# Spreading the down-weight transposes over two PSUM banks, and folding the gate/up scale into the y-scale step

A Trainium2 kernel in raw Bass, reviewed for correctness before it was run.

## The reference

~~~python
import numpy as np
import jax
import jax.numpy as jnp
def _softmax(x, axis=-1):
    return jax.nn.softmax(x, axis=axis)
def _gelu(x):
    return jax.nn.gelu(x, approximate=True)
def _silu(x):
    return jax.nn.silu(x)
def _sigmoid(x):
    return jax.nn.sigmoid(x)
def _layernorm(x, axis=-1, eps=1e-05):
    m = jnp.mean(x, axis=axis, keepdims=True)
    v = jnp.var(x, axis=axis, keepdims=True)
    return (x - m) / jnp.sqrt(v + eps)
def _scatter_add(tgt, idx, src, axis=0):
    return tgt.at[idx].add(src)
def _segment_sum(src, seg, n):
    return jax.ops.segment_sum(src, seg, n)
kernel_name = 'mk_adaln_ffn_d1_seqx_r8_feb0cd'
def setup_inputs(seed: int=0):
    np.random.seed(seed)
    _w = jnp.asarray
    def _rec_inputs():
        import jax
        import jax.numpy as jnp
        _rk = jax.random.key(seed)
        x = -0.0003929 + 0.9999 * jax.random.normal(jax.random.fold_in(_rk, 1), (64, 32, 512), jnp.float32)
        _lenS = 32 - jax.random.randint(jax.random.fold_in(_rk, 7), (64,), 0, max(1, 32 // 4) + 1, jnp.int32)
        _lenS2 = 32 - jax.random.randint(jax.random.fold_in(_rk, 8), (64,), 0, max(1, 32 // 4) + 1, jnp.int32)
        itok_B_8_3872 = jax.random.randint(jax.random.fold_in(_rk, 11), (64,), 8, 3873, jnp.int32)
        return (x, itok_B_8_3872)
    x, itok_B_8_3872 = _rec_inputs()
    def _L0_cond_setup():
        import math
        import jax, jax.numpy as jnp
        import numpy as np
        H, N, B, L = (32, 64, 16, 512)
        DT_MIN, DT_MAX = (0.001, 0.1)
        def _get_kernel(log_dt, C, log_A_real, A_imag, length):
            Cc = C[..., 0] + 1j * C[..., 1]
            dt = jnp.exp(log_dt)
            A = -jnp.exp(log_A_real) + 1j * A_imag
            dtA = A * dt[:, None]
            P = dtA[:, :, None] * jnp.arange(length, dtype=jnp.float32)
            Cs = Cc * (jnp.exp(dtA) - 1.0) / A
            K = 2.0 * jnp.einsum('hn,hnl->hl', Cs, jnp.exp(P)).real
            return K
        key = jax.random.key(seed)
        ks = jax.random.split(key, 6)
        u = jax.random.normal(ks[0], (B, H, L), dtype=jnp.float32)
        length = jax.random.randint(ks[1], (B,), 0, L)
        log_dt = jax.random.uniform(ks[2], (H,), dtype=jnp.float32) * (math.log(DT_MAX) - math.log(DT_MIN)) + math.log(DT_MIN)
        C = jax.random.normal(ks[3], (H, N, 2), dtype=jnp.float32)
        log_A_real = jnp.log(0.5 * jnp.ones((H, N), dtype=jnp.float32))
        A_imag = math.pi * jnp.broadcast_to(jnp.arange(N, dtype=jnp.float32), (H, N))
        D = jax.random.normal(ks[4], (H,), dtype=jnp.float32)
        return {'u': u, 'length': length, 'log_dt': log_dt, 'C': C, 'log_A_real': log_A_real, 'A_imag': A_imag, 'D': D}
    _L0_cond_all = _L0_cond_setup()
    _L0_cond_in = {k: v for k, v in _L0_cond_all.items() if k in ('log_dt', 'C', 'log_A_real', 'A_imag', 'D')}
    del _L0_cond_all
    def _L0_ffn_setup():
        import jax, jax.numpy as jnp
        import numpy as np
        import math
        SQRT7 = math.sqrt(7.0)
        EPS = 1e-05
        def int4_quant(x):
            beta = jnp.mean(jnp.abs(x), axis=-1, keepdims=True)
            x_q = jnp.clip(jnp.round(x * SQRT7 / (beta + EPS)), -8, 7)
            return x_q * (beta * SQRT7) / SQRT7
        def int8_quant(x):
            gamma = jnp.max(jnp.abs(x), axis=-1, keepdims=True)
            x_q = jnp.clip(jnp.round(x * 127.0 / (gamma + EPS)), -128, 127)
            return x_q * gamma / 127.0
        def bitlinear(x, w, scale):
            w_mean = jnp.mean(jnp.abs(w))
            w_q = jnp.clip(jnp.round(w / (w_mean + EPS)), -1.0, 1.0)
            w_eff = w_q * w_mean * scale
            return jnp.einsum('...i,oi->...o', x, w_eff)
        key = jax.random.key(seed)
        ks = jax.random.split(key, 4)
        H, I = (512, 1376)
        B, S = (2, 256)
        x = jax.random.normal(ks[0], (B, S, H), dtype=jnp.float32)
        w_gate = jax.random.uniform(ks[1], (I, H), jnp.float32, -1.0, 1.0) / np.sqrt(H)
        w_up = jax.random.uniform(ks[2], (I, H), jnp.float32, -1.0, 1.0) / np.sqrt(H)
        w_down = jax.random.uniform(ks[3], (H, I), jnp.float32, -1.0, 1.0) / np.sqrt(I)
        ones = jnp.ones((1,), jnp.float32)
        return {'x': x, 'w_gate': w_gate, 'w_up': w_up, 'w_down': w_down, 's_gate': ones, 's_up': ones, 's_down': ones}
    _L0_ffn_all = _L0_ffn_setup()
    _L0_ffn_in = {k: v for k, v in _L0_ffn_all.items() if k in ('w_gate', 'w_up', 'w_down', 's_gate', 's_up', 's_down')}
    del _L0_ffn_all
    return {'x': x, 'itok_B_8_3872': itok_B_8_3872, 'L0_cond_log_dt': _L0_cond_in['log_dt'], 'L0_cond_C': _L0_cond_in['C'], 'L0_cond_log_A_real': _L0_cond_in['log_A_real'], 'L0_cond_A_imag': _L0_cond_in['A_imag'], 'L0_cond_D': _L0_cond_in['D'], 'L0_ffn_w_gate': _L0_ffn_in['w_gate'], 'L0_ffn_w_up': _L0_ffn_in['w_up'], 'L0_ffn_w_down': _L0_ffn_in['w_down'], 'L0_ffn_s_gate': _L0_ffn_in['s_gate'], 'L0_ffn_s_up': _L0_ffn_in['s_up'], 'L0_ffn_s_down': _L0_ffn_in['s_down']}
def reference(x, itok_B_8_3872, L0_cond_log_dt, L0_cond_C, L0_cond_log_A_real, L0_cond_A_imag, L0_cond_D, L0_ffn_w_gate, L0_ffn_w_up, L0_ffn_w_down, L0_ffn_s_gate, L0_ffn_s_up, L0_ffn_s_down):
    import jax
    import jax.numpy as jnp
    def _L0_cond_ref(u, length, log_dt, C, log_A_real, A_imag, D):
        import math
        import jax, jax.numpy as jnp
        import numpy as np
        H, N, B, L = (32, 64, 16, 512)
        DT_MIN, DT_MAX = (0.001, 0.1)
        def _get_kernel(log_dt, C, log_A_real, A_imag, length):
            Cc = C[..., 0] + 1j * C[..., 1]
            dt = jnp.exp(log_dt)
            A = -jnp.exp(log_A_real) + 1j * A_imag
            dtA = A * dt[:, None]
            P = dtA[:, :, None] * jnp.arange(length, dtype=jnp.float32)
            Cs = Cc * (jnp.exp(dtA) - 1.0) / A
            K = 2.0 * jnp.einsum('hn,hnl->hl', Cs, jnp.exp(P)).real
            return K
        Bq, Hq, Lq = u.shape
        mask = (jnp.arange(Lq) < length[:, None]).astype(u.dtype)
        u_m = u * mask[:, None, :]
        kernel = _get_kernel(log_dt, C, log_A_real, A_imag, Lq)
        n = 2 * Lq
        k_f = jnp.fft.rfft(kernel, n=n)
        u_f = jnp.fft.rfft(u_m, n=n)
        y = jnp.fft.irfft(u_f * k_f, n=n)[..., :Lq]
        y = y + u_m * D[:, None]
        return y * mask[:, None, :]
    def _L0_ffn_ref(x, w_gate, w_up, w_down, s_gate, s_up, s_down):
        import jax, jax.numpy as jnp
        import numpy as np
        import math
        SQRT7 = math.sqrt(7.0)
        EPS = 1e-05
        def int4_quant(x):
            beta = jnp.mean(jnp.abs(x), axis=-1, keepdims=True)
            x_q = jnp.clip(jnp.round(x * SQRT7 / (beta + EPS)), -8, 7)
            return x_q * (beta * SQRT7) / SQRT7
        def int8_quant(x):
            gamma = jnp.max(jnp.abs(x), axis=-1, keepdims=True)
            x_q = jnp.clip(jnp.round(x * 127.0 / (gamma + EPS)), -128, 127)
            return x_q * gamma / 127.0
        def bitlinear(x, w, scale):
            w_mean = jnp.mean(jnp.abs(w))
            w_q = jnp.clip(jnp.round(w / (w_mean + EPS)), -1.0, 1.0)
            w_eff = w_q * w_mean * scale
            return jnp.einsum('...i,oi->...o', x, w_eff)
        xq = int4_quant(x)
        gate = bitlinear(xq, w_gate, s_gate)
        up = bitlinear(xq, w_up, s_up)
        gate = jnp.square(jax.nn.relu(gate))
        inter = int8_quant(up * gate)
        return bitlinear(inter, w_down, s_down)
    x = x + _L0_ffn_ref(_L0_cond_ref(x, itok_B_8_3872, L0_cond_log_dt, L0_cond_C, L0_cond_log_A_real, L0_cond_A_imag, L0_cond_D), L0_ffn_w_gate, L0_ffn_w_up, L0_ffn_w_down, L0_ffn_s_gate, L0_ffn_s_up, L0_ffn_s_down)
    return x
_drawn_inputs = setup_inputs
def setup_inputs(seed=0):
    import zlib
    import numpy as np
    out = dict(_drawn_inputs(seed))
    spreads = {'L0_cond_log_A_real': (-0.6931471824645996, 0.2)}
    factors = {}
    for name, (base, spread) in spreads.items():
        noise = np.random.default_rng([zlib.crc32(name.encode()), seed]).standard_normal(out[name].shape)
        drawn = base * np.exp(spread * noise) if base else spread * noise
        out[name] = jnp.asarray(drawn.astype(out[name].dtype))
    for name, factor in factors.items():
        out[name] = (out[name] * factor).astype(out[name].dtype)
    return out
~~~

## The kernel before

This version passed the check below.

Parts that the change does not touch are left out, as marked.

~~~python
from contextlib import ExitStack
import concourse.bass as bass
from concourse import mybir
P = 128
ALU = mybir.AluOpType
ACT = mybir.ActivationFunctionType
AX = mybir.AxisListType
BF16 = mybir.dt.bfloat16
F32 = mybir.dt.float32
I32 = mybir.dt.int32
ROUND = 1.5 * 2.0 ** 23
EPS = 1e-5
SQRT7 = 7.0 ** 0.5
LOG2E = 1.4426950408889634
LN2_HI, LN2_LO = 0.693145751953125, 1.42860677e-06
TWO_PI = (6.28125, 0.0019352436065673828, 6.3618434e-08)
HALF_PI = 1.5707963267948966
def adaln_ffn(nc, x, length, log_dt, C, log_A_real, A_imag, Dskip,
              w_gate, w_up, w_down, s_gate, s_up, s_down, out):
    B, H, L = x.shape
    N = log_A_real.shape[1]
    I = w_gate.shape[0]
    assert B * 2 == P and L == 4 * P and N * 2 == P and w_gate.shape[1] == L
    T = B * H // P
    KB = L // P
    IB = -(-I // P)
    IR = I - (IB - 1) * P
    HG = H // 2
    JB = 32
    JA = L // JB
    CH = [(0, 464), (464, 464), (928, I - 928)]
    NC = len(CH)
    IG = -(-IB // 2)
    SPLIT = 6
    IT_SPLIT = 6
    k_back = nc.dram_tensor("k_back", [H, L + P], F32, kind="Internal")
    with ExitStack() as ctx:
        def sb(name, shape, dt=F32):
            return ctx.enter_context(nc.sbuf_tensor(name, shape, dt))
        def psum(name):
            return ctx.enter_context(nc.psum_tensor(name, [P, 512], F32))
        def sem(name):
            return ctx.enter_context(nc.semaphore(name))
        gate_ps = [psum("gate_ps0"), psum("gate_ps1")]
        up_ps = [psum("up_ps0"), psum("up_ps1")]
        tr_act_ps = psum("tr_act_ps")
        tr_dve_ps = psum("tr_dve_ps")
        conv_ps = psum("conv_ps")
        down_ps = psum("down_ps")
        wt_ps = [up_ps[0], up_ps[1], gate_ps[0], gate_ps[1]]
        ident = sb("ident", [P, P])
        ident_bf = sb("ident_bf", [P, P], BF16)
        averaging = sb("averaging", [P, P])
        zeros = sb("zeros", [HG, P])
        round_col = sb("round_col", [P, 1])
        unround_col = sb("unround_col", [P, 1])
        steps = sb("steps", [P, L])
        par_in = sb("par_in", [HG, 5, 2, N])
        c_in = sb("c_in", [HG, 2, N, 2])
        ldt_in = sb("ldt_in", [HG, 2])
        par = sb("par", [P, 5, HG])
        ex = sb("ex", [P, 2, HG])
        ek = sb("ek", [P, 2 * HG])
        er = sb("er", [P, 2 * HG])
        eq = sb("eq", [P, 2 * HG])
        ei = sb("ei", [P, 2 * HG], I32)
        es = sb("es", [P, 2 * HG], I32)
        em = sb("em", [P, 2 * HG])
        avec = sb("avec", [P, 2, HG])
        inv_a2 = sb("inv_a2", [P, 3, HG])
        dta = sb("dta", [P, 2, 2, HG])
        tk = sb("tk", [P, 2 * HG])
        tr = sb("tr", [P, 2 * HG])
# ... lines 74 to 86 left out
        k_sb = sb("k_sb", [3 * 32, HG, JB])
        raw = [sb("raw_gate", [P, IB, L]), sb("raw_up", [P, IB, L]), sb("raw_down", [P, KB, I])]
        tern = [sb("tern_gate", [P, IB, L], BF16), sb("tern_up", [P, IB, L], BF16),
                sb("tern_down", [P, KB, I], BF16)]
        gate_t = sb("gate_t", [P, KB, I], BF16)
# ... lines 92 to 96 left out
        scl = sb("scl", [P, 3])
        wscale = sb("wscale", [P, 3])
        wscale_dn = sb("wscale_dn", [P, 1])
        len_i = sb("len_i", [P, 1], I32)
# ... lines 101 to 111 left out
        yscale = sb("yscale", [P, 1])
        beta = [sb(f"beta{p}", [P, 1]) for p in range(2)]
        gu_scale = [sb(f"gu_scale{p}", [P, 2]) for p in range(2)]
        q_t = [sb(f"q_t{p}", [P, KB, P], BF16) for p in range(2)]
        g2 = [sb(f"g2_{p}", [P, 512]) for p in range(2)]
# ... lines 117 to 148 left out
        k_summed = sem("k_summed")
        k_ready = sem("k_ready")
        w_summed = sem("w_summed")
        w_mean_ps = sem("w_mean_ps")
        winv_ready = sem("winv_ready")
        w_rounded = sem("w_rounded")
        w_tern = [sem(f"w_tern{m}") for m in range(2)]
        w_turned = sem("w_turned")
        w_copied = sem("w_copied")
        down_tern = [sem(f"down_tern{i}") for i in range(2)]
        down_turned = sem("down_turned")
        down_copied = sem("down_copied")
        xt_turned = sem("xt_turned")
        xt_copied = sem("xt_copied")
        conv_done = sem("conv_done")
        y_masked = sem("y_masked")
        y_summed = sem("y_summed")
        yscale_ready = sem("yscale_ready")
        y_rounded = sem("y_rounded")
        y_quant = sem("y_quant")
        q_turned = sem("q_turned")
        q_copied = sem("q_copied")
        gu_scale_ready = sem("gu_scale_ready")
        gu_done = sem("gu_done")
        relu_done = sem("relu_done")
        g2_ready = sem("g2_ready")
        inter_ready = sem("inter_ready")
        inter_quant = sem("inter_quant")
        it_turned = sem("it_turned")
        it_act_copied = sem("it_act_copied")
        it_dve_copied = sem("it_dve_copied")
        down_done = sem("down_done")
        out_ready = sem("out_ready")
        def wait(eng, s, v):
            if not isinstance(v, int) or v > 0:
                eng.wait_ge(s, v)
        def weight_part(m, i):
            first, n = (SPLIT * P, I) if m == 2 else (SPLIT, IB)
            cut = slice(0, first) if i == 0 else slice(first, n)
            return (slice(None), slice(None), cut) if m == 2 else (slice(None), cut, slice(None))
        def rows(t, tile, half):
            return t[:, bass.ds(2 * tile + half, 1), :].rearrange("b h s -> b (h s)")
        FIRST, LOOP0, LOOP1, LAST = -2, 2, T - 2, T
        def iterations(eng, body, last=LAST):
            for m in range(0, LOOP0):
# ... lines 194 to 199 left out
        PAR_LOADS, REST_LOADS = 5, 7
        K_EARLY = 4
        K_PARTS = [(0, 0, K_EARLY), (0, K_EARLY, HG), (1, 0, HG)]
        block = ctx.enter_context(nc.Block())
        @block.sync
        def _(sp):
# ... lines 206 to 214 left out
            def load_inner(m, w):
                full = w[0:(IB - 1) * P, :].rearrange("(c p) k -> p c k", p=P)
                sp.dma_start(raw[m][:, 0:SPLIT, :], full[:, 0:SPLIT, :]).then_inc(w_loaded[m][0], 16)
                sp.dma_start(raw[m][:, SPLIT:IB - 1, :], full[:, SPLIT:, :]).then_inc(w_loaded[m][1], 16)
                sp.dma_start(raw[m][0:IR, IB - 1, :], w[(IB - 1) * P:I, :]).then_inc(w_loaded[m][1], 16)
            load_inner(0, w_gate)
            load_inner(1, w_up)
# ... lines 222 to 224 left out
            for i in range(2):
                s = weight_part(2, i)
                sp.dma_start(raw[2][s], down_rows[s]).then_inc(w_loaded[2][i], 16)
            sp.wait_ge(zeros_ready, 1)
            for g in range(2):
# ... lines 230 to 266 left out
        def _(pool):
# ... lines 268 to 282 left out
            def weight_round(m, i):
                pool.wait_ge(winv_ready, m + 1)
                s = weight_part(m, i)
                nc.gpsimd.tensor_scalar(raw[m][s], raw[m][s], winv[:, m:m + 1], ROUND,
                                        ALU.mult, ALU.add).then_inc(w_rounded, 1)
            def weight_unround(m, i):
                pool.wait_ge(w_rounded, 5)
                s = weight_part(m, i)
                nc.gpsimd.tensor_scalar(tern[m][s], raw[m][s], 1.0, -ROUND,
                                        ALU.mult, ALU.add).then_inc(down_tern[i], 1)
            weight_round(0, 0)
            steps_done = [0]
# ... lines 295 to 304 left out
            step(tt(c2[:], w, both(par[:, 3:4]), ALU.mult))
            tt(cs[:, 0], c1[:, 0], c2[:, 1], ALU.subtract)
            step(tt(cs[:, 1], c1[:, 1], c2[:, 0], ALU.add))
            tt(c1[:], cs[:], both(avec[:, 0:1]), ALU.mult)
            step(tt(c2[:], cs[:], both(avec[:, 1:2]), ALU.mult))
            tt(cs[:, 0], c1[:, 0], c2[:, 1], ALU.add)
            step(tt(cs[:, 1], c1[:, 1], c2[:, 0], ALU.subtract))
            tt(cs[:], cs[:], both(inv_a2[:, 2:3]), ALU.mult).then_inc(cs_ready, 1)
            weight_round(0, 1)
# ... lines 314 to 318 left out
        def _(pe):
# ... lines 320 to 325 left out
            def mean(m):
                pe.wait_ge(w_summed, 2 * (m + 1))
                wait(pe, winv_ready, m)
                for i in range(2):
                    mm = pe.matmul(down_ps[:, m:m + 1], averaging[:], wsum[:, m, i:i + 1],
                                   start=(i == 0), stop=(i == 1))
                mm.then_inc(w_mean_ps, 1)
            def xt(n, j, p):
                pe.wait_ge(x_loaded[p], 32 * (j + 1))
                wait(pe, xt_copied, n)
                wait(pe, it_act_copied, n - 2)
                for i in range(KB):
                    mm = pe.transpose(tr_act_ps[:, i * P:(i + 1) * P], x_in[p][:, i * P:(i + 1) * P], ident[:])
                mm.then_inc(xt_turned, 1)
            def conv(n, j, p):
                pe.wait_ge(xt_copied, n + 1)
                pe.wait_ge(toep_loaded[p], 16 * (j + 1))
                wait(pe, y_masked, n)
                for i in range(KB):
                    for half in range(2):
                        mm = pe.matmul(conv_ps[half * B:(half + 1) * B, 0:L - i * P],
                                       x_t[:, i, half * B:(half + 1) * B], toep[p][:, half, i * P:L],
                                       start=(i == 0), stop=(i == KB - 1))
                mm.then_inc(conv_done, 1)
            def qt(n):
                pe.wait_ge(y_quant, n + 1)
                wait(pe, q_copied, n)
                wait(pe, it_dve_copied, n - 1)
                for i in range(KB):
                    mm = pe.transpose(tr_dve_ps[:, i * P // 2:(i + 1) * P // 2].bitcast(BF16),
                                      y_q[:, i * P:(i + 1) * P], ident_bf[:])
                mm.then_inc(q_turned, 1)
            def turn_inner(m, g0, groups):
                for g in groups:
                    k = g0 + g
                    pe.wait_ge(w_tern[m], 1 if 2 * g + 2 <= SPLIT else 2)
                    wait(pe, w_copied, k - 3)
                    bank = wt_ps[k % 4][:].bitcast(BF16).rearrange("p (k c) -> p k c", k=KB)
                    for c in range(2 * g, min(2 * g + 2, IB)):
                        r = P if c < IB - 1 else IR
                        o = (c - 2 * g) * P
                        for i in range(KB):
                            mm = pe.transpose(bank[:, i, o:o + r], tern[m][0:r, c, i * P:(i + 1) * P],
                                              ident_bf[0:r, 0:r])
                    mm.then_inc(w_turned, 1)
            def turn_down(g):
                pe.wait_ge(down_tern[0 if 2 * g + 2 <= SPLIT else 1], 1)
                wait(pe, down_copied, g)
                bank = down_ps[:].bitcast(BF16).rearrange("p (c o) -> p c o", c=2)
                for c in range(2 * g, min(2 * g + 2, IB)):
                    r = P if c < IB - 1 else IR
                    for i in range(KB):
                        mm = pe.transpose(bank[0:r, c - 2 * g, i * P:(i + 1) * P],
                                          tern[2][:, i, c * P:c * P + r], ident_bf[:])
                mm.then_inc(down_turned, 1)
            def keep_clock(n):
                for _ in range(n):
                    pe.matmul(conv_ps[:], ident_bf[:], steps[:, 0:L // 2].bitcast(BF16), start=True, stop=True)
            mean(0)
            pe.wait_ge(ident_ready, 1)
            pe.wait_ge(par_copied, 1)
            xt(0, 0, 0)
            mean(1)
            keep_clock(5)
            turn_inner(0, 0, range(3))
            pe.wait_ge(tables_ready, 1)
            def k_head(i, h):
                g = K_PARTS[i][0]
                one, rows_g = slice(g * N, g * N + 1), slice(g * N, (g + 1) * N)
                dst = tr_dve_ps[32 * i:32 * i + JA, h * JB:(h + 1) * JB]
                pe.matmul(dst, d_sel[one, :], d_row[one, h], start=True, stop=False)
# ... lines 397 to 408 left out
            keep_clock(2)
            conv(0, 0, 0)
            xt(1, 0, 1)
            turn_inner(1, IG, range(2, IG))
            conv(1, 0, 1)
            pe.wait_ge(k_ready, 3)
            qt(0)
            pe.wait_ge(w_copied, 2 * IG)
            def products(m, p, c):
                c0, cn = CH[c]
                bank = (NC * p + c) % 2
                pe.wait_ge(q_copied, m + 1)
                wait(pe, relu_done, NC * m + c - 1)
                wait(pe, inter_ready, NC * m + c - 1)
                for i in range(KB):
                    pe.matmul(gate_ps[bank][:, 0:cn], q_t[p][:, i, :], gate_t[:, i, c0:c0 + cn],
                              start=(i == 0), stop=(i == KB - 1))
                    mm = pe.matmul(up_ps[bank][:, 0:cn], q_t[p][:, i, :], up_t[:, i, c0:c0 + cn],
                                   start=(i == 0), stop=(i == KB - 1))
                mm.then_inc(gu_done, 1)
            def turn_inter(m, k):
                pe.wait_ge(inter_quant, m)
                pe.wait_ge(xt_copied, m + 2 if k is None else min(k + 2, T))
                for c in range(IT_SPLIT):
                    mm = pe.transpose(tr_act_ps[:, c * P // 2:(c + 1) * P // 2].bitcast(BF16),
                                      inter_q[:, c * P:(c + 1) * P], ident_bf[:])
                mm.then_inc(it_turned, 1)
                pe.wait_ge(q_copied, m + 1 if k is None else min(k + 1, T))
                for c in range(IT_SPLIT, IB):
                    r = P if c < IB - 1 else IR
                    o = (c - IT_SPLIT) * P // 2
                    mm = pe.transpose(tr_dve_ps[0:r, o:o + P // 2].bitcast(BF16),
                                      inter_q[:, c * P:c * P + r], ident_bf[:])
                mm.then_inc(it_turned, 1)
            def down(m, k):
                pe.wait_ge(it_act_copied, m)
                if k == 1:
                    pe.wait_ge(down_copied, IG)
                wait(pe, out_ready, m - 1)
                for c in range(IB):
                    if c == IT_SPLIT:
                        pe.wait_ge(it_dve_copied, m)
                    r = P if c < IB - 1 else IR
                    mm = pe.matmul(down_ps[:], i_t[0:r, c, :], down_t[0:r, c, :],
                                   start=(c == 0), stop=(c == IB - 1))
                mm.then_inc(down_done, 1)
            def body(m, j, p, k):
                if k is None or k < T:
                    products(m, p, 0)
                if k == 0:
                    mean(2)
                if k == 1:
                    turn_down(2)
                if k is None or k >= 1:
                    turn_inter(m, k)
                if k is None or k < T:
                    products(m, p, 1)
                    if k == 1:
                        turn_down(3)
                    products(m, p, 2)
                    if k == 1:
                        turn_down(4)
                if k is None or k < T - 2:
                    xt(m + 2, j + 1, p)
                if k == 0:
                    turn_down(0)
                    conv(2, 1, 0)
                if k == 1:
                    turn_down(5)
                if k is None or k >= 1:
                    down(m, k)
                if k is None or k < T - 1:
                    qt(m + 1)
                if k == 0:
                    turn_down(1)
                elif k is None or k < T - 2:
                    conv(m + 2, j + 1, p)
            iterations(pe, body)
        @block.scalar
        def _(act):
            def part(tensors, m, i):
                return tensors[m][weight_part(m, i)]
            def weight_sum(m, i):
                act.wait_ge(w_loaded[m][i], 16 if m == 2 or i == 0 else 32)
                nc.scalar.activation(part(tern, m, i), part(raw, m, i), ACT.Abs,
                                     accum_out=wsum[:, m, i:i + 1]).then_inc(w_summed, 1)
            def weight_tern(m, i):
                act.wait_ge(w_rounded, 2 * m + i + 1)
                nc.scalar.activation(part(tern, m, i), part(raw, m, i), ACT.Sign,
                                     bias=unround_col[:]).then_inc(w_tern[m], 1)
            def down_copy(g):
                act.wait_ge(down_turned, g + 1)
                c = 2 * g
                bank = down_ps[:].bitcast(BF16)
                if c < IB - 1:
                    dst, src = down_t[:, c:c + 2, :], bank.rearrange("p (c o) -> p c o", c=2)
                else:
                    dst, src = down_t[0:IR, c, :], bank[0:IR, 0:L]
                nc.scalar.activation(dst, src, ACT.Sign).then_inc(down_copied, 1)
            def xt_copy(n):
                act.wait_ge(xt_turned, n + 1)
                nc.scalar.copy(x_t[:].rearrange("p k t -> p (k t)"), tr_act_ps[:]).then_inc(xt_copied, 1)
            def y_sum(n, p):
                act.wait_ge(y_masked, n + 1)
                nc.scalar.activation(y_r[:], y[:], ACT.Abs, accum_out=ysum[p][:]).then_inc(y_summed, 1)
            def y_round(n):
                act.wait_ge(yscale_ready, n + 1)
                nc.scalar.activation(y_r[:], y[:], ACT.Identity, bias=round_col[:],
                                     scale=yscale[:]).then_inc(y_rounded, 1)
            for g in range(2):
                act.dma_start(ldt_in[:, g:g + 1],
                              log_dt[g * HG:(g + 1) * HG].rearrange("(h a) -> h a", a=1)).then_inc(par_loaded, 16)
            act.wait_ge(dve_consts, 1)
            weight_sum(0, 0)
            weight_sum(0, 1)
            weight_sum(1, 0)
            weight_sum(1, 1)
            weight_tern(0, 0)
            weight_tern(0, 1)
            xt_copy(0)
            weight_tern(1, 0)
            weight_tern(1, 1)
            weight_sum(2, 0)
            xt_copy(1)
            y_sum(0, 0)
            y_round(0)
            weight_sum(2, 1)
            def body(m, j, p, k):
                def relu_square(c):
                    cn = CH[c][1]
                    bank = (NC * p + c) % 2
                    act.wait_ge(gu_done, NC * m + c + 1)
                    wait(act, inter_ready, NC * m + c - 1)
                    nc.scalar.activation(g2[bank][:, 0:cn], gate_ps[bank][:, 0:cn], ACT.Relu,
                                         scale=gu_scale[p][:, 0:1]).then_inc(relu_done, 1)
                    act.wait_ge(relu_done, NC * m + c + 1)
                    nc.scalar.activation(g2[bank][:, 0:cn], g2[bank][:, 0:cn],
                                         ACT.Square).then_inc(g2_ready, 1)
                if k == 1:
                    down_copy(1)
                if k is None or k < T:
                    act.wait_ge(gu_scale_ready, m + 1)
                    relu_square(0)
                if k is None or k < T - 1:
                    y_sum(m + 1, 1 - p)
                if k == 1:
                    down_copy(2)
                if k is None or k >= 1:
                    act.wait_ge(it_turned, 2 * m - 1)
                    nc.scalar.copy(i_t[:, 0:IT_SPLIT, :].rearrange("p c t -> p (c t)"),
                                   tr_act_ps[:, 0:IT_SPLIT * P // 2].bitcast(BF16)).then_inc(it_act_copied, 1)
                if k is None or k < T:
                    relu_square(1)
                if k is None or k < T - 1:
                    y_round(m + 1)
                if k == 1:
                    down_copy(3)
                if k is None or k < T:
                    relu_square(2)
                if k == 1:
                    down_copy(4)
                if k is None or k < T - 2:
                    xt_copy(m + 2)
                if k == 0:
                    down_copy(0)
                if k == 1:
                    down_copy(5)
            iterations(act, body)
        @block.vector
        def _(dve):
            v = nc.vector
            count = [0]
            def mark(ins):
                ins.then_inc(dve_step, 1)
                count[0] += 1
                return count[0]
            def after(n):
                dve.wait_ge(dve_step, n)
            def step(ins):
                after(mark(ins))
            v.memset(f[:, :, :, 0], 0.0)
            v.memset(round_col[:], ROUND)
            v.memset(unround_col[:], -ROUND)
            for m in range(2):
                v.memset(raw[m][IR:P, IB - 1, :], 0.0)
            v.memset(averaging[:], 1.0 / (I * L)).then_inc(dve_consts, 1)
            v.memset(zeros[:], 0.0).then_inc(zeros_ready, 1)
            v.memset(d_sel[:, 0:JA - 1], 0.0)
            v.memset(d_sel[:, JA - 1:JA], 1.0)
# ... lines 598 to 609 left out
            FACT = [1.0]
# ... lines 611 to 614 left out
            k, r, q, i, s = two
            step(v.tensor_scalar(k, arg, LOG2E, ROUND, ALU.mult, ALU.add))
            step(v.tensor_scalar(k, k, ROUND, -127.0, ALU.subtract, ALU.max))
            step(v.scalar_tensor_tensor(out=r, in0=k, scalar=-LN2_HI, in1=arg, op0=ALU.mult, op1=ALU.add))
            n = mark(v.scalar_tensor_tensor(out=r, in0=k, scalar=-LN2_LO, in1=r, op0=ALU.mult, op1=ALU.add))
# ... lines 620 to 641 left out
            half, rest = trig[:, 0], trig[:, 1]
            e = mark(v.tensor_scalar(ek[:], re, LOG2E, ROUND, ALU.mult, ALU.add))
            t = mark(v.tensor_scalar(tk[:], im, 0.15915494309189535, ROUND, ALU.mult, ALU.add))
            after(e)
            e = mark(v.tensor_scalar(ek[:], ek[:], ROUND, -127.0, ALU.subtract, ALU.max))
            after(t)
            t = mark(v.tensor_scalar(tk[:], tk[:], ROUND, None, ALU.subtract))
            after(e)
            e = mark(v.scalar_tensor_tensor(out=er[:], in0=ek[:], scalar=-LN2_HI, in1=re, op0=ALU.mult, op1=ALU.add))
# ... lines 651 to 686 left out
            for d in range(6, 0, -1):
                if d > 3:
                    after(e)
                    e = mark(v.scalar_tensor_tensor(out=eq[:], in0=eq[:], scalar=1.0 / FACT[d - 3], in1=er[:],
                                                    op0=ALU.add, op1=ALU.mult))
                elif d == 3:
                    after(e)
                    e = mark(v.tensor_scalar(em[:], es[:].bitcast(F32), -1.0, None, ALU.add))
                    mark(v.tensor_tensor(eq[:], eq[:], es[:].bitcast(F32), ALU.mult))
                    e = mark(v.tensor_tensor(inv_a2[:, 0:2], avec[:], avec[:], ALU.mult))
                elif d == 2:
                    after(e)
                    v.tensor_tensor(em[:], em[:], eq[:], ALU.add)
                    e = mark(v.tensor_tensor(inv_a2[:, 2], inv_a2[:, 0], inv_a2[:, 1], ALU.add))
                else:
                    after(e)
                    e = mark(v.tensor_scalar(inv_a2[:, 2], inv_a2[:, 2], 0.5, None, ALU.mult))
# ... lines 704 to 719 left out
            def double(k, n, heads):
# ... lines 721 to 727 left out
                after(n1)
                n2 = mark(v.tensor_tensor(ts[0], ts[0], ts[1], ALU.subtract))
                v.tensor_tensor(f[:, 1, 0:heads, k + 1:k + n + 1], ts[2], ts[3], ALU.add)
                after(n2)
                step(v.tensor_tensor(f[:, 0, 0:heads, k + 1:k + n + 1], ts[0], fr, ALU.add))
            def weight_mean(m, step=step):
                dve.wait_ge(w_mean_ps, m + 1)
                v.tensor_copy(wscale[:, m:m + 1], down_ps[:, m:m + 1])
                step(v.tensor_scalar(weps[:, m:m + 1], down_ps[:, m:m + 1], EPS, None, ALU.add))
                v.reciprocal(winv[:, m:m + 1], weps[:, m:m + 1]).then_inc(winv_ready, 1)
            k = 1
            while k < JB:
                double(k, k, 2 * HG if k < JA else HG)
                k *= 2
                if k == 8:
# ... lines 743 to 753 left out
            dve.wait_ge(rest_loaded, 16 * REST_LOADS)
            for g in range(2):
                v.tensor_copy(d_row[g * N:g * N + 1, :, 0], d_in[g * N:g * N + 1, :])
            step(v.tensor_scalar(kb1[:], f[:, 0, 0:HG, 0:JB], 1.0, None, ALU.add))
            v.tensor_tensor(ka[:, 0, :, ::-1], ts[0], ts[1], ALU.subtract)
            v.scalar_tensor_tensor(out=ka[:, 1, :, ::-1], in0=ts[2], scalar=-1.0, in1=ts[3],
                                   op0=ALU.mult, op1=ALU.subtract).then_inc(tables_ready, 1)
            def weight_copy(m, g):
                k = m * IG + g
                dve.wait_ge(w_turned, k + 1)
                c0, c1 = 2 * g * P, min((2 * g + 2) * P, I)
                bank = wt_ps[k % 4][:].bitcast(BF16).rearrange("p (k c) -> p k c", k=KB)
                v.tensor_copy((gate_t, up_t)[m][:, :, c0:c1], bank[:, :, 0:c1 - c0]).then_inc(w_copied, 1)
            def y_mask(n):
                dve.wait_ge(conv_done, n + 1)
                v.scalar_tensor_tensor(out=y[:], in0=steps[:], scalar=lens[:], in1=conv_ps[:, ::-1],
                                       op0=ALU.is_lt, op1=ALU.mult).then_inc(y_masked, 1)
            def y_scale(n, p, step):
                dve.wait_ge(y_summed, n + 1)
                v.tensor_scalar(beta[p][:], ysum[p][:], 1.0 / L, None, ALU.mult)
                step(v.tensor_scalar(ybe[:], ysum[p][:], 1.0 / L, EPS, ALU.mult, ALU.add))
                step(v.reciprocal(yinv[:], ybe[:]))
                v.tensor_scalar(yscale[:], yinv[:], SQRT7, None, ALU.mult).then_inc(yscale_ready, 1)
            def y_quantise(n):
                dve.wait_ge(y_rounded, n + 1)
                v.tensor_scalar(y_q[:], y_r[:], ROUND, -8.0, ALU.subtract, ALU.max).then_inc(y_quant, 1)
            def q_copy(n, p):
                dve.wait_ge(q_turned, n + 1)
                v.tensor_scalar(q_t[p][:].rearrange("p k t -> p (k t)"), tr_dve_ps[:, 0:L // 2].bitcast(BF16),
                                7.0, None, ALU.min).then_inc(q_copied, 1)
            def k_copy(i):
                g, h0, h1 = K_PARTS[i]
                dve.wait_ge(k_summed, min(i, 1) + 1)
                rows_i = slice(32 * i, 32 * i + JA)
                bank = tr_dve_ps[rows_i, :].rearrange("a (h b) -> a h b", b=JB)
                v.tensor_copy(k_sb[rows_i, h0:h1, :], bank[:, h0:h1, ::-1]).then_inc(k_ready, 1)
            def gu_scales(n, p):
                v.tensor_scalar(gu_scale[p][:], wscale[:, 0:2], beta[p][:], None,
                                ALU.mult).then_inc(gu_scale_ready, 1)
            weight_copy(0, 0)
            weight_copy(0, 1)
            k_copy(0)
            weight_copy(0, 2)
            v.tensor_copy(lens[:], len_i[:])
            step(v.tensor_tensor(wscale[:, 0:2], wscale[:, 0:2], scl[:, 0:2], ALU.mult))
            k_copy(1)
            k_copy(2)
            for g in range(3, IG):
                weight_copy(0, g)
            for g in range(2):
                weight_copy(1, g)
            y_mask(0)
            weight_copy(1, 2)
            y_scale(0, 0, step)
            weight_copy(1, 3)
            weight_copy(1, 4)
            y_quantise(0)
            gu_scales(0, 0)
            weight_copy(1, 5)
            q_copy(0, 0)
            y_mask(1)
            STEPS = 7
            BEFORE = [count[0]]
            def body(m, j, p, k):
                done = [0]
                def step(ins):
                    ins.then_inc(dve_step, 1)
                    done[0] += 1
                    dve.wait_ge(dve_step, BEFORE[0] + done[0] if k is not None
                                else BEFORE[0] + STEPS * (m - LOOP0) + done[0])
                def gated(c):
                    c0, cn = CH[c]
                    bank = (NC * p + c) % 2
                    dve.wait_ge(g2_ready, NC * m + c + 1)
                    v.scalar_tensor_tensor(out=inter[:, c0:c0 + cn], in0=up_ps[bank][:, 0:cn],
                                           scalar=gu_scale[p][:, 1:2], in1=g2[bank][:, 0:cn],
                                           op0=ALU.mult, op1=ALU.mult).then_inc(inter_ready, 1)
                    dve.wait_ge(inter_ready, NC * m + c + 1)
                    return v.tensor_reduce(imax[:, c:c + 1], inter[:, c0:c0 + cn], AX.X, ALU.max,
                                           apply_absolute_value=True)
                if k == 0:
                    weight_mean(2, step)
                    dve.wait_ge(winv_ready, 3)
                    v.scalar_tensor_tensor(out=wscale_dn[:], in0=wscale[:, 2:3], scalar=1.0 / 127.0,
                                           in1=scl[:, 2:3], op0=ALU.mult, op1=ALU.mult)
                    s = weight_part(2, 0)
                    step(v.tensor_scalar(raw[2][s], raw[2][s], winv[:, 2:3], ROUND, ALU.mult, ALU.add))
                if k is None or k < T:
                    gated(0)
                if k is None or k < T - 1:
                    y_scale(m + 1, 1 - p, step)
                if k == 0:
                    v.tensor_scalar(tern[2][s], raw[2][s], ROUND, None, ALU.subtract).then_inc(down_tern[0], 1)
                if k is None or k >= 1:
                    dve.wait_ge(it_turned, 2 * m)
                    nb = IB - 1 - IT_SPLIT
                    v.tensor_copy(i_t[:, IT_SPLIT:IB - 1, :].rearrange("p c t -> p (c t)"),
                                  tr_dve_ps[:, 0:nb * P // 2].bitcast(BF16))
                    v.tensor_copy(i_t[0:IR, IB - 1, :], tr_dve_ps[0:IR, nb * P // 2:(nb + 1) * P // 2].bitcast(BF16)
                                  ).then_inc(it_dve_copied, 1)
                if k is None or k < T:
                    gated(1)
                if k is None or k < T - 1:
                    y_quantise(m + 1)
                if k is None or k < T:
                    step(gated(2))
                if k is None or k < T - 1:
                    q_copy(m + 1, 1 - p)
                if k is None or k < T:
                    step(v.tensor_reduce(gamma[:], imax[:], AX.X, ALU.max))
                    v.tensor_scalar(oscale[p][:], gamma[:], wscale_dn[:], None, ALU.mult)
                    step(v.tensor_scalar(gam127[:], gamma[:], EPS, 1.0 / 127.0, ALU.add, ALU.mult))
                    step(v.reciprocal(iscale[:], gam127[:]))
                    step(v.tensor_scalar(inter[:], inter[:], iscale[:], ROUND, ALU.mult, ALU.add))
                    v.tensor_scalar(inter_q[:], inter[:], ROUND, None, ALU.subtract).then_inc(inter_quant, 1)
                if k is None or k < T - 1:
                    gu_scales(m + 1, 1 - p)
                if k is None or k >= 1:
                    dve.wait_ge(down_done, m)
                    half = (m - 1) // 2 if k is not None else (j - 1 + p)
                    dve.wait_ge(res_loaded[1 - p], 32 * (half + 1))
                    if k is None or half > 0:
                        dve.wait_ge(stored[1 - p], 32 * half)
                    v.scalar_tensor_tensor(out=o_sb[1 - p][:], in0=down_ps[:], scalar=oscale[1 - p][:],
                                           in1=x_res[1 - p][:], op0=ALU.mult, op1=ALU.add).then_inc(out_ready, 1)
                if k is None or k < T - 2:
                    y_mask(m + 2)
                if k is not None:
                    BEFORE[0] += done[0]
                else:
                    assert done[0] == STEPS, done
                    if p == 1:
                        BEFORE[0] += STEPS * (LOOP1 - LOOP0)
            iterations(dve, body)
_INS = ['x', 'itok_B_8_3872', 'L0_cond_log_dt', 'L0_cond_C', 'L0_cond_log_A_real', 'L0_cond_A_imag', 'L0_cond_D',
        'L0_ffn_w_gate', 'L0_ffn_w_up', 'L0_ffn_w_down', 'L0_ffn_s_gate', 'L0_ffn_s_up', 'L0_ffn_s_down']
_OUTS = [((64, 32, 512), 'float32')]
def kernel(**inputs):
    import numpy as _np
# ... lines 893 to 897 left out
    for name in _INS:
        a = _np.ascontiguousarray(inputs[name])
        arrays[f"in_{name}_dram"] = a
        args.append(nc.dram_tensor(f"in_{name}_dram", a.shape, _mybir.dt.from_np(a.dtype), kind="ExternalInput").ap())
    for i, (shape, dtype) in enumerate(_OUTS):
        dt = _mybir.dt.from_np(_np.dtype(dtype))
        args.append(nc.dram_tensor(f"out_{i}_dram", shape, dt, kind="ExternalOutput").ap())
# ... lines 905 to 908 left out
~~~

## The change

The transposes of the ternary down weights used to go through `down_ps` one group at a time, so the tensor engine waited for each copy before it could start the next group. The change adds a `down_bank` table that lends `conv_ps` to groups 2 and 4 between two convolutions, and it moves the groups and their copies to new places in the first two trips. It also drops the `gu_scale_ready` semaphore by computing `gu_scale` inside `y_scale`, just before the instruction that raises `yscale_ready`. The first trips should then stall less, with the same arithmetic.

~~~diff
--- before.py
+++ after.py
@@ -47,8 +47,9 @@
         tr_dve_ps = psum("tr_dve_ps")
         conv_ps = psum("conv_ps")
         down_ps = psum("down_ps")
         wt_ps = [up_ps[0], up_ps[1], gate_ps[0], gate_ps[1]]
+        down_bank = [down_ps, down_ps, conv_ps, down_ps, conv_ps, down_ps]
         ident = sb("ident", [P, P])
         ident_bf = sb("ident_bf", [P, P], BF16)
         averaging = sb("averaging", [P, P])
         zeros = sb("zeros", [HG, P])
@@ -167,9 +168,8 @@
         y_rounded = sem("y_rounded")
         y_quant = sem("y_quant")
         q_turned = sem("q_turned")
         q_copied = sem("q_copied")
-        gu_scale_ready = sem("gu_scale_ready")
         gu_done = sem("gu_done")
         relu_done = sem("relu_done")
         g2_ready = sem("g2_ready")
         inter_ready = sem("inter_ready")
@@ -369,10 +369,14 @@
                                               ident_bf[0:r, 0:r])
                     mm.then_inc(w_turned, 1)
             def turn_down(g):
                 pe.wait_ge(down_tern[0 if 2 * g + 2 <= SPLIT else 1], 1)
-                wait(pe, down_copied, g)
-                bank = down_ps[:].bitcast(BF16).rearrange("p (c o) -> p c o", c=2)
+                if g % 2 == 1 or g == 0:
+                    wait(pe, down_copied, max(g - 1, 0 if g == 0 else 1))
+                else:
+                    wait(pe, down_copied, g - 2)
+                    pe.wait_ge(y_masked, 3)
+                bank = down_bank[g][:].bitcast(BF16).rearrange("p (c o) -> p c o", c=2)
                 for c in range(2 * g, min(2 * g + 2, IB)):
                     r = P if c < IB - 1 else IR
                     for i in range(KB):
                         mm = pe.transpose(bank[0:r, c - 2 * g, i * P:(i + 1) * P],
@@ -457,33 +461,30 @@
                     products(m, p, 0)
                 if k == 0:
                     mean(2)
                 if k == 1:
-                    turn_down(2)
+                    turn_down(1)
                 if k is None or k >= 1:
                     turn_inter(m, k)
                 if k is None or k < T:
                     products(m, p, 1)
                     if k == 1:
+                        turn_down(2)
                         turn_down(3)
                     products(m, p, 2)
                     if k == 1:
                         turn_down(4)
+                        turn_down(5)
                 if k is None or k < T - 2:
                     xt(m + 2, j + 1, p)
-                if k == 0:
-                    turn_down(0)
-                    conv(2, 1, 0)
-                if k == 1:
-                    turn_down(5)
                 if k is None or k >= 1:
                     down(m, k)
                 if k is None or k < T - 1:
                     qt(m + 1)
+                if k is None or k < T - 2:
+                    conv(m + 2, j + 1, p)
                 if k == 0:
-                    turn_down(1)
-                elif k is None or k < T - 2:
-                    conv(m + 2, j + 1, p)
+                    turn_down(0)
             iterations(pe, body)
         @block.scalar
         def _(act):
             def part(tensors, m, i):
@@ -498,9 +499,9 @@
                                      bias=unround_col[:]).then_inc(w_tern[m], 1)
             def down_copy(g):
                 act.wait_ge(down_turned, g + 1)
                 c = 2 * g
-                bank = down_ps[:].bitcast(BF16)
+                bank = down_bank[g][:].bitcast(BF16)
                 if c < IB - 1:
                     dst, src = down_t[:, c:c + 2, :], bank.rearrange("p (c o) -> p c o", c=2)
                 else:
                     dst, src = down_t[0:IR, c, :], bank[0:IR, 0:L]
@@ -543,37 +544,36 @@
                                          scale=gu_scale[p][:, 0:1]).then_inc(relu_done, 1)
                     act.wait_ge(relu_done, NC * m + c + 1)
                     nc.scalar.activation(g2[bank][:, 0:cn], g2[bank][:, 0:cn],
                                          ACT.Square).then_inc(g2_ready, 1)
+                if k is None or k < T:
+                    act.wait_ge(yscale_ready, m + 1)
+                    relu_square(0)
                 if k == 1:
                     down_copy(1)
-                if k is None or k < T:
-                    act.wait_ge(gu_scale_ready, m + 1)
-                    relu_square(0)
                 if k is None or k < T - 1:
                     y_sum(m + 1, 1 - p)
-                if k == 1:
-                    down_copy(2)
                 if k is None or k >= 1:
                     act.wait_ge(it_turned, 2 * m - 1)
                     nc.scalar.copy(i_t[:, 0:IT_SPLIT, :].rearrange("p c t -> p (c t)"),
                                    tr_act_ps[:, 0:IT_SPLIT * P // 2].bitcast(BF16)).then_inc(it_act_copied, 1)
                 if k is None or k < T:
                     relu_square(1)
+                if k == 1:
+                    down_copy(2)
                 if k is None or k < T - 1:
                     y_round(m + 1)
                 if k == 1:
                     down_copy(3)
                 if k is None or k < T:
                     relu_square(2)
                 if k == 1:
                     down_copy(4)
+                    down_copy(5)
                 if k is None or k < T - 2:
                     xt_copy(m + 2)
                 if k == 0:
                     down_copy(0)
-                if k == 1:
-                    down_copy(5)
             iterations(act, body)
         @block.vector
         def _(dve):
             v = nc.vector
@@ -772,8 +772,9 @@
                 dve.wait_ge(y_summed, n + 1)
                 v.tensor_scalar(beta[p][:], ysum[p][:], 1.0 / L, None, ALU.mult)
                 step(v.tensor_scalar(ybe[:], ysum[p][:], 1.0 / L, EPS, ALU.mult, ALU.add))
                 step(v.reciprocal(yinv[:], ybe[:]))
+                v.tensor_scalar(gu_scale[p][:], wscale[:, 0:2], beta[p][:], None, ALU.mult)
                 v.tensor_scalar(yscale[:], yinv[:], SQRT7, None, ALU.mult).then_inc(yscale_ready, 1)
             def y_quantise(n):
                 dve.wait_ge(y_rounded, n + 1)
                 v.tensor_scalar(y_q[:], y_r[:], ROUND, -8.0, ALU.subtract, ALU.max).then_inc(y_quant, 1)
@@ -786,11 +787,8 @@
                 dve.wait_ge(k_summed, min(i, 1) + 1)
                 rows_i = slice(32 * i, 32 * i + JA)
                 bank = tr_dve_ps[rows_i, :].rearrange("a (h b) -> a h b", b=JB)
                 v.tensor_copy(k_sb[rows_i, h0:h1, :], bank[:, h0:h1, ::-1]).then_inc(k_ready, 1)
-            def gu_scales(n, p):
-                v.tensor_scalar(gu_scale[p][:], wscale[:, 0:2], beta[p][:], None,
-                                ALU.mult).then_inc(gu_scale_ready, 1)
             weight_copy(0, 0)
             weight_copy(0, 1)
             k_copy(0)
             weight_copy(0, 2)
@@ -807,9 +805,8 @@
             y_scale(0, 0, step)
             weight_copy(1, 3)
             weight_copy(1, 4)
             y_quantise(0)
-            gu_scales(0, 0)
             weight_copy(1, 5)
             q_copy(0, 0)
             y_mask(1)
             STEPS = 7
@@ -841,10 +838,8 @@
                 if k is None or k < T:
                     gated(0)
                 if k is None or k < T - 1:
                     y_scale(m + 1, 1 - p, step)
-                if k == 0:
-                    v.tensor_scalar(tern[2][s], raw[2][s], ROUND, None, ALU.subtract).then_inc(down_tern[0], 1)
                 if k is None or k >= 1:
                     dve.wait_ge(it_turned, 2 * m)
                     nb = IB - 1 - IT_SPLIT
                     v.tensor_copy(i_t[:, IT_SPLIT:IB - 1, :].rearrange("p c t -> p (c t)"),
@@ -854,8 +849,10 @@
                 if k is None or k < T:
                     gated(1)
                 if k is None or k < T - 1:
                     y_quantise(m + 1)
+                if k == 0:
+                    v.tensor_scalar(tern[2][s], raw[2][s], ROUND, None, ALU.subtract).then_inc(down_tern[0], 1)
                 if k is None or k < T:
                     step(gated(2))
                 if k is None or k < T - 1:
                     q_copy(m + 1, 1 - p)
@@ -865,10 +862,8 @@
                     step(v.tensor_scalar(gam127[:], gamma[:], EPS, 1.0 / 127.0, ALU.add, ALU.mult))
                     step(v.reciprocal(iscale[:], gam127[:]))
                     step(v.tensor_scalar(inter[:], inter[:], iscale[:], ROUND, ALU.mult, ALU.add))
                     v.tensor_scalar(inter_q[:], inter[:], ROUND, None, ALU.subtract).then_inc(inter_quant, 1)
-                if k is None or k < T - 1:
-                    gu_scales(m + 1, 1 - p)
                 if k is None or k >= 1:
                     dve.wait_ge(down_done, m)
                     half = (m - 1) // 2 if k is not None else (j - 1 + p)
                     dve.wait_ge(res_loaded[1 - p], 32 * (half + 1))
~~~

## The check

The check is the build for the chip, then a run in the instruction-level simulator with its race detector on. The run must end, and the outputs must be finite and agree with the reference within bounds. The ways it can end:

A. it passes
B. a data race: two accesses to the same memory (SBUF, PSUM or DRAM) that nothing orders, a PSUM bank conflict among them
C. a semaphore race: a wait that different increments can meet, or an increment or clear that is not ordered with a wait and can change what the wait sees
D. deadlock or hang: instructions wait on each other for ever, whether the build finds the cycle, the simulator stops, or the run times out
E. NaN or inf turns up in an output or on the way
F. wrong values: finite, but they differ from the reference by more than the check allows
G. a read of memory that was never written or still holds another tile's data, or an access out of bounds
H. the build refuses the kernel: no space, an operand or instruction that the hardware rules do not allow, or a check of the builder such as low-precision accumulation
I. the chip stops the program with an error

## The review, before the run

Sizes: T = 16, KB = 4, IB = 11, IG = 6, SPLIT = 6. Groups 0 to 2 need `down_tern[0]` and groups 3 to 5 need `down_tern[1]`.

**Scale folding: safe.**
- In `y_scale`, two `step` waits stand between the write of `beta[p]` and its read by the new `gu_scale` instruction.
- `wscale[:, 0:2]` receives its `scl` factor under a `step` before `y_scale(0, 0, step)`.
- `yscale_ready` is raised by the next Vector instruction, so ACT's `act.wait_ge(yscale_ready, m + 1)` covers `gu_scale`. Vector's own read in `gated` follows `g2_ready`, which comes after that wait.
- Reuse of `gu_scale[1 - p]` is safe, because ACT's last read in trip m-1 precedes `gated(2)`, which waited on its `g2_ready`, and Vector's own read in `gated(2)` is covered by the `inter_ready` wait right after it.
- `STEPS` stays 7: two in `y_scale`, one on `gated(2)`, four after it.

**Trip k = 0: safe.**
- PE now runs `qt(1)`, `conv(2, 1, 0)`, `turn_down(0)`. `conv` needs `xt_copied` 3, and ACT reaches `xt_copy(2)` before `down_copy(0)`.
- `turn_down(0)` has no `down_copied` wait. It overwrites the mean in `down_ps` only after `down_tern[0]`, which Vector raises after `weight_mean(2, step)` has read the mean.

**Trip k = 1: no cycle found.**
- `turn_down(5)` needs `down_copied` 4. ACT reaches `down_copy(3)` using `gu_done` 5, `down_turned` 4 and `yscale_ready` 3, among others, all available earlier.
- `down(1, 1)` waits for `down_copied` 6. That also protects `conv(3)`, which follows it in `conv_ps`.

**Reuse of `down_ps` by groups 0, 1, 3, 5.** A count of c means that copies 0 to c-1 are done.
- Group 1 follows group 0 and waits for 1.
- Group 3 follows group 1 and waits for `max(2, 1)` = 2.
- Group 5 follows group 3 and waits for 4.
- All three are exact.

**Reuse of `conv_ps` by groups 2, 4.**
- Group 2 follows conv(2). `pe.wait_ge(y_masked, 3)` means `y_mask(2)` has read the bank, so this is right.
- Group 4 follows group 2 and needs `down_copy(2)` finished, which is `down_copied >= 3`. The code says `wait(pe, down_copied, g - 2)`, which is 2. That proves only copies 0 and 1, and `turn_down(3)` has already waited for it.
- `y_masked` 3 is also long since met, so it adds nothing.

**Does any other wait order `down_copy(2)` before `turn_down(4)`?**
- ACT in k = 1 runs `relu_square(0)`, `down_copy(1)`, `y_sum`, the `i_t` copy, `relu_square(1)`, `down_copy(2)`, `y_round`, and so on.
- After group 2, PE waits on `down_tern[1]`, `down_copied` 2, and, in `products(1, 1, 2)`, `relu_done` 4 and `inter_ready` 4.
- `relu_done` 4 is the Relu of chunk 0, before `down_copy(1)`. `inter_ready` 4 comes from `gated(0)`, which depends only on that chunk.
- `down_tern[1]` comes from the Pool engine and does not depend on this copy.
- `relu_done` 6 or `y_rounded` 3 would imply the copy, but PE waits on neither by then.
- So PE's transposes into `conv_ps` and ACT's Sign read of `conv_ps` are unordered.

The overlap is also plausible in time. From `gu_done` 5, ACT needs a Relu and a Square over 464 columns and then a 1024-element copy, roughly 2.5 µs. PE needs 16 transposes and eight 448-column matmuls, also roughly 2.5 µs. The PSUM page of the Trainium skill says that a TensorE write and a ScalarE access on one bank and quadrant at once is a collision, which the chip does not arbitrate. The race detector should report this pair even if the values happen to survive.

Shapes are unchanged: two 512-column bf16 groups fill one 2 KiB bank, and group 5 uses 96 rows on both sides. `conv(3)` restarts with `start=True`.

Least trusted: the `g - 2` wait in `turn_down` at g = 4.

A 5%, B 89%, C 1%, D 1%, E 0.5%, F 2%, G 0.5%, H 0.5%, I 0.5%

Forecast: B

## The result

The version failed with a data race.

~~~text
RaceCondition: Single-core race (core 0)
WRITE(inter) without proper synchronization with prior op READ(inter) which is DVE instruction #179, but this WRITE is only synchronized with DVE instructions through #178.
Prior Instruction I-1626 : DVE TensorScalarPtr wait:S[dve_step]>=80 out=[dt.bfloat16@inter_q_set:[[1376, 128], [1, 1376]]] in=[dt.float32@inter_set:[[1376, 128], [1, 1376]], 12582912] op0=AluOpType.subtract reverse0=False op1=AluOpType.bypass reverse1=False apply_transpose=False is_tensor_scalar_addr=False is_scalar_tensor_tensor=False is_tensor_tensor_scan=False negate_second_output=False  update:S[inter_quant]++1
Current Instruction I-1630 : DVE TensorScalarPtr wait:S[g2_ready]>=4 out=[dt.float32@inter_set:[[1376, 128], [1, 464]]] in=[dt.float32@up_ps1_set:[[512, 128], [1, 464]], dt.float32@gu_scale1_set+1:[[2, 128], [1, 1]], dt.float32@g2_1_set:[[512, 128], [1, 464]]] op0=AluOpType.mult reverse0=False op1=AluOpType.mult reverse1=False apply_transpose=False is_tensor_scalar_addr=False is_scalar_tensor_tensor=True is_tensor_tensor_scan=False negate_second_output=False  update:S[inter_ready]++1
~~~

## The repair

A later version passed the same check. Against the failing version:

~~~diff
--- before.py
+++ after.py
@@ -364,22 +364,22 @@
                     for c in range(2 * g, min(2 * g + 2, IB)):
                         r = P if c < IB - 1 else IR
                         o = (c - 2 * g) * P
                         for i in range(KB):
                             mm = pe.transpose(bank[:, i, o:o + r], tern[m][0:r, c, i * P:(i + 1) * P],
                                               ident_bf[0:r, 0:r])
                     mm.then_inc(w_turned, 1)
             def turn_down(g):
                 pe.wait_ge(down_tern[0 if 2 * g + 2 <= SPLIT else 1], 1)
-                if g % 2 == 1 or g == 0:
-                    wait(pe, down_copied, max(g - 1, 0 if g == 0 else 1))
-                else:
-                    wait(pe, down_copied, g - 2)
+                earlier = [h for h in range(g) if down_bank[h] is down_bank[g]]
+                if earlier:
+                    pe.wait_ge(down_copied, earlier[-1] + 1)
+                if down_bank[g] is conv_ps:
                     pe.wait_ge(y_masked, 3)
                 bank = down_bank[g][:].bitcast(BF16).rearrange("p (c o) -> p c o", c=2)
                 for c in range(2 * g, min(2 * g + 2, IB)):
                     r = P if c < IB - 1 else IR
                     for i in range(KB):
                         mm = pe.transpose(bank[0:r, c - 2 * g, i * P:(i + 1) * P],
                                           tern[2][:, i, c * P:c * P + r], ident_bf[:])
                 mm.then_inc(down_turned, 1)
             def keep_clock(n):
@@ -829,18 +829,20 @@
                     return v.tensor_reduce(imax[:, c:c + 1], inter[:, c0:c0 + cn], AX.X, ALU.max,
                                            apply_absolute_value=True)
                 if k == 0:
                     weight_mean(2, step)
                     dve.wait_ge(winv_ready, 3)
                     v.scalar_tensor_tensor(out=wscale_dn[:], in0=wscale[:, 2:3], scalar=1.0 / 127.0,
                                            in1=scl[:, 2:3], op0=ALU.mult, op1=ALU.mult)
                     s = weight_part(2, 0)
                     step(v.tensor_scalar(raw[2][s], raw[2][s], winv[:, 2:3], ROUND, ALU.mult, ALU.add))
+                if k is None or 1 <= k < T:
+                    dve.wait_ge(inter_quant, m)
                 if k is None or k < T:
                     gated(0)
                 if k is None or k < T - 1:
                     y_scale(m + 1, 1 - p, step)
                 if k is None or k >= 1:
                     dve.wait_ge(it_turned, 2 * m)
                     nb = IB - 1 - IT_SPLIT
                     v.tensor_copy(i_t[:, IT_SPLIT:IB - 1, :].rearrange("p c t -> p (c t)"),
                                   tr_dve_ps[:, 0:nb * P // 2].bitcast(BF16))
~~~

## Which parts matter

Each of these was run through the same check:

- only the part of the repair at lines 373 to 376 (from `if g % 2 == 1 or g == 0:`) of the failing version: failed with a data race, as before
- only the part of the repair at lines 838 to 838 (from `if k is None or k < T:`) of the failing version: failed with a data race ("PsumBankConflict: PSUM bank conflict (core 0): Activation READ(conv_ps) and the earlier PE WRITE(conv_ps) both use PSUM bank 6, partitions 0-31, and nothing orders them: the earlier instruction is PE instruction #345 and engine Activation is only synchronized with PE instructions through #321. Two engines may not access one 2048-byte PSUM bank within the same 32-partition quadrant at the same time, reads included and whether or not their bytes overlap (here partitions 0-127 on PE and 0-127 on Activation): the bank is one single-ported RAM per partition a")

## Why

Two orders are missing. The check stopped at the one that executes first.

**The reported race, on `inter`.** The current instruction waits for `g2_ready` ≥ 4. In `gated`, the value is `NC * m + c + 1` with NC = 3, so m = 1 and c = 0. Bank (3·1 + 0) % 2 = 1 agrees with `up_ps1`, `g2_1` and `gu_scale1`. It is therefore the write of `inter[:, 0:464]` in trip 1.

The prior instruction reads all 1376 columns of `inter` into `inter_q` and raises `inter_quant`. Before that write, only trip 0's quantise fits.

The quantise is not wrapped in `step`, so Vector does not wait for it before that write. Its own wait, `dve_step` ≥ 80, is the `step` on the rounding of `inter` just before it. That explains synchronisation "through #178" but not #179.

In the version before, the order came indirectly:
- `gu_scales(m + 1, 1 - p)` stood after the quantise and raised `gu_scale_ready`.
- ACT waited for `gu_scale_ready` before `relu_square(0)` of the next trip.
- That call raises `g2_ready`, on which `gated(0)` waits.

The change moved the multiplication into `y_scale(m + 1, 1 - p, step)`, which runs before the quantise in the same trip. ACT now waits for `yscale_ready`, so the chain begins too early.

No other path replaces it. `products(1, 1, 0)` waits for `q_copied` 2, `relu_done` 2 and `inter_ready` 2, all raised before the quantise. PE waits for `inter_quant` only in `turn_inter`, after those products. `y_mask(2)` follows the quantise, but PE's wait for `y_masked` 3 comes later still. Counted the same way, the order is missing in later trips too.

**The second race, on `conv_ps`.** Group 4 reuses the bank of group 2, so it needs `down_copied` 3. `wait(pe, down_copied, g - 2)` gives 2, which covers copies 0 and 1 only. With the `inter` wait alone in place, the tool reports an Activation read of `conv_ps` against a PE write.

Activation reads this bank only in `down_copy(2)` and `down_copy(4)`. The latter waits for group 4 itself, and `down(1, 1)` waits for all six copies before `conv(3)`. The pair must be `down_copy(2)` and `turn_down(4)`. The gap from #321 to #345 is 24, which matches eight transposes of group 3, eight matmuls of `products(1, 1, 2)` and eight transposes of group 4, if each counts as one instruction.

**The repair.** `dve.wait_ge(inter_quant, m)` before `gated(0)` requires the quantises of trips 0 to m-1, each the last reader of `inter` in its trip. In `turn_down`, `earlier[-1] + 1` gives 1, 2, 3 and 4 for groups 1, 3, 4 and 5. Only group 4's number differs from the failing version. Group 2 still waits for `y_masked` 3.

Both are real orders, so they cure rather than silence. The runs of parts show that both are needed: the `turn_down` part alone fails as before, and the `inter` wait alone exposes the bank conflict. The rest of the rewritten condition changes no count.

The evidence does not show whether either race altered any value in the simulator.

## On a chip

For `inter`, no harm is shown: both accesses are on the Vector engine's in-order queue with at least `y_mask(2)` between them, and the stale data measured on the VectorE page of the Trainium skill is read-after-write, not this write after a read. For `conv_ps`, the code lets PE overwrite group 2 before its copy, which would leave wrong down weights. Where the accesses overlap in time, the skill's PSUM page says the hardware does not arbitrate, raises `PSUM_COLLISION` and can return wrong data.

## The review in hindsight

The letter was right, but the fault named was not the one the check met first. The `g - 2` wait at group 4 is a real race, and the run with only the `inter` wait reports it.

The reported race was passed over under the heading "Scale folding: safe." That section followed `beta`, `wscale` and `gu_scale` through the new place of the instruction. It checked the removed `gu_scale_ready` only as protection of `gu_scale`, and never listed what else its wait had ordered.

The code would have shown it. Reuse of `inter` from trip to trip needs trip m's quantise finished before trip m+1's `gated(0)`. The removed lines put `gu_scales(m + 1, 1 - p)` directly after `inter_quant`, while the new `yscale_ready` is raised between `gated(0)` and `gated(1)` of the same trip. Asking what now orders `inter`, which the review never lists, would have found it before any run.

## What to carry to other kernels

When a semaphore is removed or its increment moved earlier, list every earlier instruction on the raising engine that its wait used to cover, not only the value it was named for. A buffer reused from trip to trip may have had its only order through that wait, even where reader and writer share an engine. When one bank becomes several, derive each reuse wait from the last earlier user of that same bank; where that user is a group whose copies raise one count in order from group 0, the value is its index plus one. Stopping at the first race found can hide another that executes sooner.
